# A change to a kernel

A Trainium2 kernel in Tile. Each change is traced through the code before it is run; then its result is given, and at the end why.

## The inputs

From the reference program:

~~~python
kernel_name = 'mk_decoder_postln_d2_seqx_r4_9e67c5'
~~~

The reference program's inputs, by name, type and shape:

~~~text
x: float32 [16, 128, 256]
ctx_1024: float32 [16, 128, 256]
fside_BxSxS2_0: float32 [16, 128, 128]
mask_SxS2_ik0: int32 [128, 128]
L0_attn_gate_norm_w: float32 [256]
L0_attn_gate_w: float32 [8, 256]
L0_attn_shared_gate_w: float32 [1024, 256]
L0_attn_shared_down_w: float32 [256, 512]
L0_attn_expert_gate_w: float32 [8, 1024, 256]
L0_attn_expert_down_w: float32 [8, 256, 512]
L0_xattn_Wq: float32 [256, 256]
L0_xattn_bq: float32 [256]
L0_xattn_Wk: float32 [256, 256]
L0_xattn_bk: float32 [256]
L0_xattn_Wv: float32 [256, 256]
L0_xattn_bv: float32 [256]
L0_xattn_Wo: float32 [256, 256]
L0_xattn_bo: float32 [256]
L0_xattn_distance_scaling: float32 []
L0_ffn_kernel: float32 [256, 256]
L0_ffn_bias: float32 [256]
L0_ffn_a: float32 [256, 16]
L0_ffn_b: float32 [16, 256]
L1_attn_norm_w: float32 [256]
L1_attn_in_proj_w: float32 [256, 1288]
L1_attn_conv_w: float32 [768, 4]
L1_attn_conv_b: float32 [768]
L1_attn_dt_bias: float32 [8]
L1_attn_A_log: float32 [8]
L1_attn_D: float32 [8]
L1_attn_ssm_norm_w: float32 [512]
L1_attn_out_proj_w: float32 [512, 256]
L1_attn_scorer_w1: float32 [256, 64]
L1_attn_scorer_w2: float32 [64, 1]
L1_attn_summ_w: float32 [256, 64]
L1_attn_q_w: float32 [256, 64]
L1_attn_k_w: float32 [64, 64]
L1_attn_v_w: float32 [64, 256]
L1_attn_gate_w: float32 [512, 256]
L1_xattn_W_q: float32 [256, 1024]
L1_xattn_W_k: float32 [256, 1024]
L1_xattn_W_v: float32 [256, 1024]
L1_xattn_W_o: float32 [1024, 256]
L1_ffn_gate_w: float32 [8, 256]
L1_ffn_w_gate: float32 [8, 1024, 256]
L1_ffn_w_up: float32 [8, 1024, 256]
L1_ffn_w_down: float32 [8, 256, 1024]
~~~

## The kernel

This version passes the check below. Parts that the changes do not touch are left out, as marked.

~~~python
from contextlib import ExitStack
from types import SimpleNamespace
import concourse.bass as bass
import concourse.tile as tile
from concourse import mybir
from concourse.masks import make_identity
F32 = mybir.dt.float32
F16 = mybir.dt.float16
BF16 = mybir.dt.bfloat16
I32 = mybir.dt.int32
U32 = mybir.dt.uint32
AF = mybir.ActivationFunctionType
# ... lines 13 to 17 left out
NB = 16
# ... lines 19 to 50 left out
    def new(self, pool, shape, dtype, tag, bufs=None):
        return pool.tile(shape, dtype, name=tag, tag=tag, bufs=bufs)
# ... lines 53 to 75 left out
    def transposed(self, ps, dst, tiles, tag, scale=None):
# ... lines 77 to 86 left out
NE = 8
# ... lines 88 to 92 left out
def stage0(K, early, ahead, late, late_dram, context):
    tc, nc = K.tc, K.nc
    x = K.x
    with ExitStack() as ctx:
        wp = ctx.enter_context(tc.tile_pool(name="s0_w", bufs=3))
        keep = ctx.enter_context(tc.tile_pool(name="s0_keep", bufs=1))
        work = ctx.enter_context(tc.tile_pool(name="s0_work", bufs=2))
        small = ctx.enter_context(tc.tile_pool(name="s0_small", bufs=4))
        dram = ctx.enter_context(tc.tile_pool(name="s0_dram", bufs=1, space=DRAM))
        ps = ctx.enter_context(tc.tile_pool(name="s0_ps", bufs=2, space=PSUM))
        ctx.enter_context(tc.manual_schedule())
        raw, made, held = {}, {}, {}
# ... lines 105 to 110 left out
        halves = [(what, i) for what in "kv" for i in range(2)]
# ... lines 112 to 124 left out
        xT = []
        for g in range(4):
            t = K.new(wp, [P, KD, 4 * P], F32, "q", bufs=5)
            nc.sync.dma_start(t, K.ins["xT"].rearrange("(k p) n -> p k n", p=P)[:, :, 4 * g * P:4 * (g + 1) * P])
            xT.append(t)
# ... lines 130 to 150 left out
        at = K.new(keep, [P, NE], F32, "at")
# ... lines 152 to 167 left out
        def weights(e):
# ... lines 169 to 175 left out
            back = K.new(small, [P, 2], F32, "w_back", bufs=10)
            made[e] = (q[0], q[1][:, 0, :].rearrange("p (k n) -> p k n", n=D), back)
# ... lines 178 to 190 left out
            def means():
                nc.vector.tensor_tensor(back, held[e], parts, ALU.mult)
                nc.vector.tensor_scalar(back, back, 1e-5, None, ALU.max)
                nc.vector.reciprocal(s, back)
# ... lines 195 to 230 left out
        def logits(g):
# ... lines 232 to 235 left out
            for k in range(KD):
                nc.tensor.matmul(
                    held["lgT"][32 * g:32 * g + 32, :], gwp[:, k, :], xT[g][:, k, :], start=(k == 0), stop=(k == KD - 1),
# ... lines 239 to 354 left out
        groups, tiles = [], []
# ... lines 356 to 405 left out
        pg, py, sg, h, pt, hT, po = {}, {}, {}, {}, {}, {}, {}
# ... lines 407 to 443 left out
        def turn(n):
            pt[n] = K.new(ps, [P, 4, P], F32, "ps_t")
            for k in range(4):
                nc.tensor.transpose(pt[n][:, k, :], h[n][:, k * P:(k + 1) * P], K.ident)
# ... lines 448 to 477 left out
        def out_of(bank, to, on_vector):
            t = K.new(work, [P, 512], F32, "kv", bufs=3)
# ... lines 480 to 559 left out
        for n in range(2, 9):
            job(n, next, route, None)
# ... lines 562 to 569 left out
        for n in range(N + 3):
# ... lines 571 to 588 left out
            if 0 < n <= N:
                turn(n - 1)
# ... lines 591 to 600 left out
            for f, args in jobs.get(n, ()):
# ... lines 602 to 609 left out
            if n >= 4:
                for tag in ("ps_k", "ps_g") if n + 2 >= N else ("ps_k",):
                    held["tag"] = tag
                    b = next(made_banks, None)
# ... lines 614 to 617 left out
        assert next(made_banks, None) is None
# ... lines 619 to 652 left out
        K.load(pool, n, [P, KD, D], rearr="(k p) n -> p k n", p=P)
# ... lines 654 to 656 left out
        K.load(pool, n, [P, KD], rearr="(k p) -> p k", p=P) for n in ("l0x_bq", "l0x_bk", "l0x_bv")
# ... lines 658 to 662 left out
def stage1(K, w, w2, ctxT, room, after_experts):
    tc, nc = K.tc, K.nc
    x = K.x
    with ExitStack() as ctx:
        keep = ctx.enter_context(tc.tile_pool(name="s1_keep", bufs=1))
        grp = ctx.enter_context(tc.tile_pool(name="s1_grp", bufs=2))
        work = ctx.enter_context(tc.tile_pool(name="s1_work", bufs=2))
        small = ctx.enter_context(tc.tile_pool(name="s1_small", bufs=4))
        ps = ctx.enter_context(tc.tile_pool(name="s1_ps", bufs=4, space=PSUM))
# ... lines 672 to 703 left out
        nc.vector.tensor_reduce(am, w2.kernel, AX.XY, ALU.max, apply_absolute_value=True)
# ... lines 705 to 712 left out
        s, pss, m, pt, ts, qT, xT = {}, {}, {}, {}, {}, {}, {}
        t, tT, pd, ri, po, oT, py, r, mv, rs, yT = ({} for _ in range(11))
# ... lines 715 to 730 left out
        def turn(g):
            xT[g] = K.new(grp, [P, KD, 512], F32, "xT")
            for k in range(KD):
                px = K.new(ps, [P, 512], F32, "ps_m")
                for i in range(4):
                    nc.tensor.transpose(px[:, i * P:(i + 1) * P], x[4 * g + i][:, k * P:(k + 1) * P], K.ident)
                yield px, xT[g][:, k, :], None
        def queries(g, c):
# ... lines 739 to 741 left out
            for k in range(KD):
                nc.tensor.matmul(pq, w.q[:, k, c * P:(c + 1) * P], xT[g][:, k, :], start=(k == 0), stop=(k == 1))
# ... lines 744 to 893 left out
        out_of(list(turn(0)))
        values(2)
        for c in range(KD):
            out_of(queries(0, c))
# ... lines 898 to 902 left out
        for n in range(NB + 4):
# ... lines 904 to 940 left out
            if prev:
                exp(n - 1, 1, range(6, 8))
                sums = added(n - 1)
                next(sums)
# ... lines 945 to 961 left out
            if prev:
                next(sums)
                next(sums)
                next(sums, None)
# ... lines 966 to 975 left out
            if g < 3 and i == 1:
                banks = list(turn(g + 1))
            elif g < 3 and i > 1:
                banks = list(queries(g + 1, i - 2))
# ... lines 980 to 1002 left out
    w.kernel = K.load(pool, "l0f_kernel", [P, KD, D], rearr="(k p) n -> p k n", p=P)
# ... lines 1004 to 1007 left out
SH = 8
# ... lines 1009 to 1014 left out
SLOTS = 50
# ... lines 1016 to 1055 left out
def ssm(K, w, m):
    tc, nc = K.tc, K.nc
    x = K.x
    with ExitStack() as ctx:
        grp = ctx.enter_context(tc.tile_pool(name="s3_grp", bufs=2))
        work = ctx.enter_context(tc.tile_pool(name="s3_work", bufs=2))
        small = ctx.enter_context(tc.tile_pool(name="s3_small", bufs=2))
        ps = ctx.enter_context(tc.tile_pool(name="s3_ps", bufs=2, space=PSUM))
# ... lines 1064 to 1099 left out
        W = [P, NB, SH]
        dt = K.new(grp, W, F32, "dt", bufs=1)
        da = K.new(grp, W, F32, "da", bufs=1)
        def steps():
# ... lines 1104 to 1117 left out
            v = K.new(small, W, F32, "v", bufs=1)
# ... lines 1119 to 1123 left out
            e = K.new(small, W, F32, "e", bufs=1)
            nc.scalar.activation(e, v, AF.Abs)
            nc.scalar.activation(e, e, AF.Exp, scale=-1.0)
            u = K.new(small, W, F32, "u", bufs=1)
            nc.vector.tensor_scalar(u, e, 1.0, None, ALU.add)
            lost = K.new(small, W, F32, "lost", bufs=1)
# ... lines 1130 to 1136 left out
            nc.vector.tensor_tensor(da, dt, w.a.unsqueeze(1).to_broadcast(W), ALU.mult)
# ... lines 1138 to 1229 left out
        def ranked(g):
            mine = slice(4 * g, 4 * g + 4)
            W = [P, 4, P]
            diag = K.new(work, W, F32, "acc")
            nc.vector.tensor_tensor(
                diag, K.ident.unsqueeze(1).to_broadcast(W), m.score[:, mine].unsqueeze(2).to_broadcast(W), ALU.mult,
            )
            prow = K.new(ps, W, F32, "ps_m", bufs=3)
# ... lines 1238 to 1244 left out
        def counted(g):
            mine = slice(4 * g, 4 * g + 4)
            W = [P, 4, P]
# ... lines 1248 to 1251 left out
            nc.vector.tensor_tensor(
                own, m.row[:, mine, :], m.key[:, mine].unsqueeze(2).to_broadcast(W), ALU.is_equal,
            )
            nc.vector.tensor_tensor(own, own, K.lower.unsqueeze(1).to_broadcast(W), ALU.mult)
# ... lines 1256 to 1278 left out
        for n in range(NB + 3):
# ... lines 1280 to 1301 left out
            if n > 2 and (n - 3) % 4 == 3:
                ranked((n - 3) // 4)
                for k in {6: (0,), 10: (1,), 18: (2, 3)}.get(n, ()):
                    counted(k)
def memory(K, w, m, kv):
    tc, nc = K.tc, K.nc
    x = K.x
    with ExitStack() as ctx:
        one = ctx.enter_context(tc.tile_pool(name="s3m_one", bufs=1, side="right"))
        work = ctx.enter_context(tc.tile_pool(name="s3m_work", bufs=2, side="right"))
        small = ctx.enter_context(tc.tile_pool(name="s3m_small", bufs=4, side="right"))
        ps = ctx.enter_context(tc.tile_pool(name="s3m_ps", bufs=2, space=PSUM))
        ctx.enter_context(tc.manual_schedule(engines={mybir.EngineType.PE}))
        parts = kv.parts(kv.ahead)
        def meanwhile(n):
            for _ in range(n):
                next(parts, None)
# ... lines 1319 to 1326 left out
        W = [P, NB // 2, SLOTS]
        for i in range(2):
            mine = slice(i * NB // 2, (i + 1) * NB // 2)
            ph = pick[:, mine, :]
            nc.vector.tensor_tensor(
                ph, iota.unsqueeze(1).to_broadcast(W), rank[:, mine].unsqueeze(2).to_broadcast(W), ALU.is_equal,
            )
            nc.vector.tensor_tensor(ph, ph, valid[:, mine].unsqueeze(2).to_broadcast(W), ALU.mult)
# ... lines 1335 to 1347 left out
        nc.tensor.matmul(ptot, K.ones, sums, start=True, stop=True)
# ... lines 1349 to 1352 left out
        some = K.new(small, [P, 1], F32, "some")
        nc.vector.tensor_scalar(some, count, 0.0, 0.5, ALU.is_gt, ALU.mult)
        nc.vector.tensor_tensor(cond, cond, some, ALU.mult)
# ... lines 1356 to 1363 left out
        H = [P, 8, SLOTS]
        for i in range(2):
            ph = prob[:, 8 * i:8 * i + 8, :]
            pl = K.new(ps, H, F32, "ps_m")
# ... lines 1368 to 1370 left out
            nc.vector.tensor_tensor(ph, pl, off.unsqueeze(1).to_broadcast(H), ALU.add)
            t = K.new(small, [P, 8], F32, "sm")
            nc.vector.tensor_reduce(t, ph, AX.X, ALU.max)
            nc.vector.tensor_tensor(ph, ph, t.unsqueeze(2).to_broadcast(H), ALU.subtract)
# ... lines 1375 to 1378 left out
            nc.vector.tensor_tensor(ph, ph, t.unsqueeze(2).to_broadcast(H), ALU.mult)
# ... lines 1380 to 1409 left out
        kv.rest = parts
# ... lines 1411 to 1430 left out
class Early4:
    def __init__(self, K, pool):
        self.K = K
        self.k, self.v = (
            {i: K.new(pool, [P, 4 * 2 * P], F32, f"{t}{i}") for i in range(2 * Context4.ahead, NB)} for t in "kv"
        )
    def banks(self, what, half, w, ctxT, new):
        nc, G = self.K.nc, Context4.G
        for g in range(Context4.ahead, NB // G):
            for i in range(2):
                b = G * g + i
                bank = new()
                if what == "k":
                    to = self.k[2 * g + half][:, 512 * i:512 * i + 512]
                    for j in range(2):
                        at = slice((2 * i + j) * P, (2 * i + j + 1) * P)
                        for k in range(KD):
                            nc.tensor.matmul(
                                bank[:, 2 * P * j:2 * P * (j + 1)], w[:, k, at], ctxT[:, k, G * g * P:G * (g + 1) * P],
# ... lines 1450 to 1458 left out
class Context4:
    G = 2
    ahead = 3
    def __init__(self, K, w, ctxT, ring, ps, early):
        self.K, self.w, self.ctxT, self.ring, self.ps, self.early = K, w, ctxT, ring, ps, early
# ... lines 1464 to 1472 left out
    def project(self, dst, wt, src, scale):
        K, nc = self.K, self.K.nc
        for c in range(0, NC, 2):
            pq = K.new(self.ps, [P, 2, self.G * P], F32, "ps_m")
# ... lines 1477 to 1486 left out
    def keys(self, g):
        n = self.G * P
# ... lines 1489 to 1491 left out
        K, nc = self.K, self.K.nc
# ... lines 1493 to 1503 left out
    def parts(self, pairs):
        for g in range(pairs):
            yield from self.keys(g)
            for i in range(self.G):
                yield from self.values(self.G * g + i)
def all_of(parts):
    for _ in parts:
        pass
def stage4(K, w, kv, r5, res):
    tc, nc = K.tc, K.nc
    x = K.x
    with ExitStack() as ctx:
        keep = ctx.enter_context(tc.tile_pool(name="s4_keep", bufs=1))
        grp = ctx.enter_context(tc.tile_pool(name="s4_grp", bufs=2))
        work = ctx.enter_context(tc.tile_pool(name="s4_work", bufs=2))
        small = ctx.enter_context(tc.tile_pool(name="s4_small", bufs=4))
        ps = ctx.enter_context(tc.tile_pool(name="s4_ps", bufs=2, space=PSUM))
# ... lines 1521 to 1524 left out
        G = kv.G
        xT, qT, s, m, t, pt, po, oT, py, r, mv, rs = ({} for _ in range(12))
        kT, v = kv.kT, kv.v
        def turn(g):
            xT[g] = K.new(grp, [P, KD, G * P], F32, "xT", bufs=1)
            px = K.new(kv.ps, [P, KD, G * P], F32, "ps_m")
            for k in range(KD):
                for i in range(G):
                    nc.tensor.transpose(px[:, k, i * P:(i + 1) * P], x[G * g + i][:, k * P:(k + 1) * P], K.ident)
            nc.scalar.copy(xT[g], px)
        def queries(g):
            qT[g] = [K.new(grp, [P, 4, 2 * P], F32, f"qT{j}") for j in range(2)]
            yield from kv.project(qT[g], w.q, xT[g], HK ** -0.5)
        def half(b, j):
            return s[b][:, 8 * j:8 * j + 8, :]
        def scores(b, j):
            g, at = divmod(b, G)
            mine = slice(at * P, at * P + P)
            if j == 0:
                s[b] = K.new(work, [P, NH, P], F32, "s")
            pss = K.new(ps, [P, 2, 4, P], F32, "ps_s")
            for c in range(4):
                for i in range(2):
                    rows = slice(64 * i, 64 * i + 64)
                    nc.tensor.matmul(
                        pss[:, i, c, :], qT[g][j][rows, c, mine], kT[g][j][rows, c, mine], start=True, stop=True,
                    )
            nc.vector.tensor_tensor(
                half(b, j), pss.rearrange("p r c k -> p (r c) k"), hide.unsqueeze(1).to_broadcast([P, 8, P]), ALU.add,
            )
            m[j] = K.new(small, [P, 8], F32, f"m{j}", bufs=2)
            nc.vector.tensor_reduce(m[j], half(b, j), AX.X, ALU.max, negate=True)
            t[j] = K.new(small, [P, 8], F32, f"t{j}", bufs=2)
        def exp(b, j, which):
            for i in which:
                at = half(b, j)[:, i, :]
                nc.scalar.activation(at, at, AF.Exp, bias=m[j][:, i:i + 1], accum_out=t[j][:, i:i + 1])
        def weighted(b, j):
            nc.vector.reciprocal(t[j], t[j])
            nc.gpsimd.tensor_tensor(half(b, j), half(b, j), t[j].unsqueeze(2).to_broadcast([P, 8, P]), ALU.mult)
        def turn_weights(b, i):
            pt[i] = K.new(ps, [P, 4, P], F32, "ps_t")
            for j in range(4):
                nc.tensor.transpose(pt[i][:, j, :], s[b][:, 4 * i + j, :], K.ident)
        def turned(b, i):
            (nc.vector.tensor_copy if i % 2 else nc.scalar.copy)(s[b][:, 4 * i:4 * i + 4, :], pt[i])
        def attend4(b, j):
            if j == 0:
                oT[b] = K.new(work, [P, NC, P], F32, "oT")
            po[j] = K.new(ps, [P, 4, P], F32, "ps_t")
            for c in range(4):
                for i in range(2):
                    nc.tensor.matmul(
                        po[j][64 * i:64 * i + 64, c, :], v[b][:, 2 * (4 * j + c) + i, :], s[b][:, 8 * j + 4 * i + c, :],
                        start=True, stop=True,
                    )
            nc.scalar.copy(oT[b][:, 4 * j:4 * j + 4, :], po[j])
        def product(b):
            py[b] = K.new(kv.ps, [P, D], F32, "ps_m")
            for c in range(NC):
                nc.tensor.matmul(py[b], oT[b][:, c, :], w.o[c // 4][:, c % 4, :], start=(c == 0), stop=(c == NC - 1))
        def residual(b):
            r[b] = K.new(work, [P, D], F32, "r")
            nc.vector.tensor_tensor(r[b], x[b], py[b], ALU.add)
            st = K.new(small, [P, 6], F32, "ln_st")
            nc.vector.bn_stats(st, r[b])
            mv[b] = K.new(small, [P, 2], F32, "ln_mv")
            nc.vector.bn_aggr(mv[b], st)
            rs[b] = K.new(small, [P, 1], F32, "ln_rs")
            K.rsqrt(small, rs[b], mv[b][:, 1:2], 1.0, 1e-5, "ln_t")
        def normed(b):
            nc.vector.tensor_scalar(x[b], r[b], mv[b][:, 0:1], rs[b], ALU.subtract, ALU.mult)
        asked = {}
        def some(held, at, make, n):
            if at not in held:
                held[at] = make(at)
            for _ in range(n):
                next(held[at])
                yield
        def fillers(n):
            if n < 2:
                for _ in range((3, 100)[n]):
# ... lines 1607 to 1615 stand in the diff
            if i == 0:
                hid.append(K.new(work, [P, NH, P], F32, "s").rearrange("p (c t) q -> p c (t q)", t=2))
            pss = K.new(ps, [P, 2, 2, H * TOK], F32, "ps_s")
            res.hidden(
                first, 0, range(2 * i, 2 * i + 2), slice(0, H * TOK), pss[:, 0], pss[:, 1], hid[0][:, 2 * i:2 * i + 2, :],
            )
        def first_down(g):
            pss = K.new(ps, [P, 2, 4, P], F32, "ps_s").rearrange("p i c q -> p (i c q)")
            y = K.new(work, [P, D], F32, "y5")
            res.down(first, 0, g, pss[:, :D], y, lambda c: hid[0][:, c, g * P:(g + 1) * P])
        hid = []
        turn(0)
        for _ in queries(0):
            pass
        turn(1)
        for n in range(NB):
            old, last = n > 0, n > 1
            g, i = divmod(n, G)
            parts = fillers(n)
            scores(n, 0)
            exp(n, 0, range(8))
# ... lines 1637 to 1645 stand in the diff
                r5.turn(n - 3, small, kv.ps)
            if i == 1 and g + 2 < NB // G:
                turn(g + 2)
            if n in (11, 12, 13):
                next(early, None)
            weighted(n, 0)
            exp(n, 1, range(0, 3))
            if old:
                turn_weights(n - 1, 0)
                turned(n - 1, 0)
            next(parts, None)
            if n in (11, 12):
                next(early)
            exp(n, 1, range(3, 6))
            if old:
                turn_weights(n - 1, 1)
# ... lines 1662 to 1667 stand in the diff
            exp(n, 1, range(6, 8))
            if old:
                turn_weights(n - 1, 2)
                turned(n - 1, 2)
            next(parts, None)
            if old:
# ... lines 1674 to 1679 stand in the diff
            all_of(parts)
            if old:
                attend4(n - 1, 1)
            if n == 12:
                next(early)
            if i == 1 and g + kv.ahead < NB // G:
                kv.fetch_keys(g + kv.ahead)
            if old and n - 1 + G * kv.ahead < NB:
                kv.fetch_values(n - 1 + G * kv.ahead)
            if n == 13:
                first = load5(
                    K, 0, lambda i, shape: K.new(kv.ring, [P, 4, 2 * P], F32, "ring").rearrange("p c n -> p (c n)")
                    if len(shape) == 2 else K.new(kv.ring, [P, 4, 2 * P], F32, "ring"),
                )
        b = NB - 1
        turn_weights(b, 0)
        turned(b, 0)
        product(b - 1)
        residual(b - 1)
        turn_weights(b, 1)
        turned(b, 1)
        r5.turn(b - 2, small, kv.ps)
        turn_weights(b, 2)
        turned(b, 2)
        normed(b - 1)
        first_hidden(0)
        turn_weights(b, 3)
        turned(b, 3)
        r5.gauge(b - 2, kv.ps)
        attend4(b, 0)
        r5.turn(b - 1, small, kv.ps)
        attend4(b, 1)
        first_hidden(1)
        product(b)
        residual(b)
        first_hidden(2)
        normed(b)
        r5.turn(b, small, kv.ps)
        r5.gauge(b - 1, kv.ps)
        r5.gauge(b, kv.ps)
        next(late)
        next(late)
        first_hidden(3)
        for _ in range(5):
            next(late)
        first_down(0)
# ... lines 1726 to 1732 stand in the diff
def load5(K, e, tile):
    w = SimpleNamespace()
    w.gate, w.up, w.down = [], [], []
    for i, (n, dst) in enumerate((("l1f_gateT", w.gate), ("l1f_upT", w.up))):
        for k in range(KD):
            t = tile(2 * i + k, [P, FI])
            K.nc.sync.dma_start(t, K.ins[n][e][k * P:(k + 1) * P, :])
            dst.append(t)
    for i in range(2):
        t = tile(4 + i, [P, 4, D])
        K.nc.sync.dma_start(t, K.ins["l1f_downT"][e].rearrange("(k p) n -> p k n", p=P)[:, 4 * i:4 * i + 4, :])
        w.down.append(t)
    return w
class Routes:
    def __init__(self, K, pool):
        self.K = K
        self.gw = K.load(pool, "l1f_gate_wT", [P, KD, NE], rearr="(k p) e -> p k e", p=P)
# ... lines 1750 to 1756 stand in the diff
        for k in range(KD):
            nc.tensor.transpose(pt[:, k, :], K.x[b][:, k * P:(k + 1) * P], K.ident)
        self.xT[b] = K.new(work, [P, KD, P], F32, "xT5", bufs=2)
        nc.scalar.copy(self.xT[b], pt)
    def gauge(self, b, ps):
        K, nc = self.K, self.K.nc
        pa = K.new(ps, [P, NE], F32, "ps_m")
        for k in range(KD):
            nc.tensor.matmul(pa, self.xT[b][:, k, :], self.gw[:, k, :], start=(k == 0), stop=(k == KD - 1))
        nc.vector.tensor_copy(self.aff[:, b, :], pa)
    def choose(self, a, e, work, ps):
        K, nc = self.K, self.K.nc
        n = (e - a) * NE
        aff = self.aff[:, a:e, :]
        W = [P, e - a, NE]
        t = K.new(work, W[:2], F32, f"sm{a}", bufs=2)
        nc.vector.tensor_reduce(t, aff, AX.X, ALU.max)
        nc.vector.tensor_tensor(aff, aff, t.unsqueeze(2).to_broadcast(W), ALU.subtract)
        nc.scalar.activation(aff, aff, AF.Exp)
        yield
        t = K.new(work, W[:2], F32, f"sm{a}", bufs=2)
        nc.vector.tensor_reduce(t, aff, AX.X, ALU.add)
        nc.vector.reciprocal(t, t)
        nc.vector.tensor_tensor(aff, aff, t.unsqueeze(2).to_broadcast(W), ALU.mult)
        yield
        pt = K.new(ps, [n, P], F32, "ps_m")
        nc.tensor.transpose(pt, aff.rearrange("p b e -> p (b e)"), K.ident)
        left = K.new(work, [P, P], F32, "left5", bufs=1)[:n]
        nc.vector.tensor_copy(left, pt)
        for _ in range(TOK // 8):
            yield
            best = K.new(work, [P, 8], F32, "best5", bufs=2)[:n]
            nc.vector.max(best, left)
            nc.vector.match_replace(left, best, left, -1.0)
        sel = K.new(work, [P, P], F32, "sel5", bufs=1)[:n]
        nc.vector.tensor_scalar(sel, left, 0.0, None, ALU.is_lt)
        nc.vector.tensor_tensor_scan(left, K.ones[:n, :], sel, 0.0, ALU.mult, ALU.add)
        nc.vector.tensor_tensor(left, left, sel, ALU.mult)
        nc.vector.tensor_scalar(left, left, 1.0, None, ALU.subtract)
        yield
        pt = K.new(ps, [P, n], F32, "ps_m")
        nc.tensor.transpose(pt, left, K.ident[:n, :n])
# ... lines 1799 to 1813 stand in the diff
        nc.scalar.copy(self.xin[:, :, :, b * TOK:(b + 1) * TOK], pg)
    def ways(self, g, work, ps, ring):
        K, nc = self.K, self.K.nc
        back = K.new(ring, [P, 4, 2 * P], F32, "half", bufs=4).rearrange("p i (j t) -> p i j t", j=2)
        self.back.append(back)
        for i in range(0, 4, 2):
            pb = K.new(ps, [P, 2, 2, P], F32, "ps_m")
            for j in range(2):
                b = 4 * g + i + j
                gated = K.new(work, [P, NE, TOK], F32, "gated", bufs=2)
                nc.gpsimd.tensor_tensor(
                    gated, self.hot(b, work), self.aff[:, b, :].unsqueeze(2).to_broadcast([P, NE, TOK]), ALU.mult,
                )
                for k in range(2):
                    nc.tensor.transpose(
                        pb[:, j, k, :], gated[:, 4 * k:4 * k + 4, :].rearrange("p e t -> p (e t)"), K.ident,
                    )
            nc.vector.tensor_copy(back[:, i:i + 2, :, :], pb)
class Results:
    def __init__(self, K, r, ring):
        self.K, self.r, self.ring = K, r, ring
    def hidden(self, w, e, chunks, cols, pg, pu, h):
        nc = self.K.nc
        for m, ps in ((w.gate, pg), (w.up, pu)):
            for j, c in enumerate(chunks):
                for k in range(KD):
                    nc.tensor.matmul(
                        ps[:, j, :], m[k][:, c * P:(c + 1) * P], self.r.xin[:, k, e, cols],
                        start=(k == 0), stop=(k == KD - 1),
                    )
        nc.scalar.activation(h, pg, AF.Silu)
        nc.vector.tensor_tensor(h, h, pu, ALU.mult)
    def down(self, w, e, g, pd, y, rows):
        K, nc = self.K, self.K.nc
        for c in range(FI // P):
            nc.tensor.matmul(pd, rows(c), w.down[c // 4][:, c % 4, :], start=(c == 0), stop=(c == FI // P - 1))
        nc.scalar.copy(y, pd)
        if e % 4 == 0:
            if g == 0:
                self.y = []
            self.y.append(K.new(self.ring, [P, 4, D], F32, "ring"))
        at = slice(e % 4 * TOK, e % 4 * TOK + TOK)
        for i in range(4):
            nc.sync.dma_start(self.y[g][at, i, :], y[i * TOK:i * TOK + TOK, :])
def stage5(K, r, res, wp, first, out, ring):
    tc, nc = K.tc, K.nc
    x = K.x
    with ExitStack() as ctx:
        work = ctx.enter_context(tc.tile_pool(name="s5_work", bufs=2))
        small = ctx.enter_context(tc.tile_pool(name="s5_small", bufs=4))
        ps = ctx.enter_context(tc.tile_pool(name="s5_ps", bufs=2, space=PSUM))
        def tile_of(i, shape):
            return K.new(wp, shape, F32, f"w5_{i}")
        weights = [first, load5(K, 1, tile_of)]
        for e in range(NE):
            w = weights[e]
            hid = []
            n = 2 if e == 0 else 1
            wide = NB * TOK // n
            for c in range(0, FI // P, n):
                pg, pu = (K.new(ps, [P, n, wide], F32, t) for t in ("ps_g", "ps_m"))
                h = K.new(work, [P, n, wide], F32, "h", bufs=12)
                res.hidden(w, e, range(c, c + n), slice(NB * TOK - wide, NB * TOK), pg, pu, h)
                hid += [h[:, j, :] for j in range(n)]
            if e + 2 < NE:
                weights.append(load5(K, e + 2, tile_of))
            for g in range(4 - 4 // n, 4):
                y = K.new(work, [P, D], F32, "y", bufs=4)
                at = (g - 4 + 4 // n) * P
                res.down(w, e, g, K.new(ps, [P, D], F32, "ps_y"), y, lambda c: hid[c][:, at:at + P])
            if e == 0:
                for g in range(4):
                    r.ways(g, small, ps, ring)
            if e % 4 < 3:
                continue
            for b in range(NB):
                g, i = divmod(b, 4)
                po = K.new(ps, [P, D], F32, "ps_o")
                nc.tensor.matmul(po, r.back[g][:, i, e // 4, :], res.y[g][:, i, :], start=True, stop=True)
                nc.vector.tensor_tensor(x[b], x[b], po, ALU.add)
# ... lines 1894 to 1897 left out
def decoder(tc, ins, out):
    with ExitStack() as ctx:
        K = Kernel(tc, ins, ctx)
        def pool(stack, name, **kw):
            return stack.enter_context(tc.tile_pool(name=name, **{"bufs": 1, **kw}))
        with ExitStack() as until4:
# ... lines 1904 to 1926 left out
            def between():
# ... lines 1928 to 1930 left out
                w.kv = Context4(K, w.four, w.ctxT, ring, ps, context)
                return w.kv
            with until3:
                stage3(K, w.three, between)
            r5 = Routes(K, pool(ctx, "routes"))
            res = Results(K, r5, w.kv.ring)
            first = stage4(K, w.four, w.kv, r5, res)
        p5 = pool(ctx, "w_5", bufs=2)
        stage5(K, r5, res, p5, first, out, w.kv.ring)
def layout(inputs):
# ... lines 1941 to 1945 left out
    a = {
        "x": i["x"],
        "xT": T(i["x"].reshape(tokens, D)),
# ... lines 1949 to 1991 left out
~~~

## The check

Each version is built for the chip and then run in the instruction-level simulator with its race detector on. The run must end, and the outputs must be finite and agree with the reference within bounds. A version can fail by a data race, a semaphore race, a deadlock, NaN or inf, wrong values, a read of memory that it has not written, or a refusal by the build. The simulator fills memory that was never written with NaN and refuses most reads of bytes that still belong to an earlier tile. Tile gives a tile its slot at its first write; tiles of one tag take their slots in the order in which the code first writes them, while other ready work may be reordered; a deadlock over slots is found when the kernel is built. The race detector takes semaphore waits and drains, with what follows from them, as order. Queue order serves between TensorE's matmuls and transposes, except in the row-tile case below; on another engine it does not order a compute instruction's write after an earlier compute instruction's read, whatever the distance. It also counts as data races, when nothing orders them, two engines on one PSUM bank and 32-partition quadrant, reads included; two matmuls from different row tiles of one tiling mode into one bank and quadrant; and two Pool instructions in which different Q7 cores both read or both write the same 16 partitions, the cores being counted from each operand's start partition. A wait on an engine's compute instruction covers its earlier compute instructions. Most reads of SBUF or PSUM bytes last written under another tensor's name are refused, padding included.

## Change 1, to the kernel above

~~~diff
--- before.py
+++ after.py
@@ -1607,9 +1607,10 @@
                     if next(kv.rest, kv) is kv:
                         break
                     yield
-            for b in {13: (0, 1), 14: (2, 3, 4, 5), 15: (6, 7)}.get(n, ()):
+            for b in taken.get(n, ()):
                 r5.take(b, small, kv.ps)
                 yield
+        taken = {13: (0, 1), 14: (2, 3, 4, 5), 15: (6, 7)}
         H = NB // 2
         early, late = r5.choose(0, H, small, kv.ps), r5.choose(H, NB, small, kv.ps)
         def first_hidden(i):
@@ -1637,9 +1638,10 @@
             if last:
                 product(n - 2)
                 residual(n - 2)
+            for b in taken.get(n, ()):
+                r5.want(b, small)
             scores(n, 1)
-            if g + 1 < NB // G:
-                all_of(some(asked, g + 1, queries, 2))
+            more = some(asked, g + 1, queries, 2) if g + 1 < NB // G else iter(())
             if last:
                 normed(n - 2)
             if n > 2:
@@ -1662,6 +1664,7 @@
                 turned(n - 1, 1)
             if n > 2:
                 r5.gauge(n - 3, kv.ps)
+            next(more, None)
             next(parts, None)
             if n in (11, 12):
                 next(early)
@@ -1674,6 +1677,7 @@
                 turn_weights(n - 1, 3)
                 turned(n - 1, 3)
             weighted(n, 1)
+            all_of(more)
             next(parts, None)
             if old:
                 attend4(n - 1, 0)
@@ -1726,7 +1730,10 @@
         first_down(1)
         all_of(late)
         for b in range(H, NB):
-            r5.take(b, small, kv.ps)
+            r5.want(b, small)
+            if b > H:
+                r5.take(b - 1, small, kv.ps)
+        r5.take(NB - 1, small, kv.ps)
     return first
 TOK = 32
 FI = 1024
@@ -1750,7 +1757,7 @@
         self.aff = K.new(pool, [P, NB, NE], F32, "aff")
         self.pos = K.new(pool, [P, NB, NE], F32, "pos")
         self.xin = K.new(pool, [P, KD, NE, NB * TOK], F32, "xin")
-        self.xT, self.back = {}, []
+        self.xT, self.back, self.hots = {}, [], {}
     def turn(self, b, work, ps):
         K, nc = self.K, self.K.nc
         pt = K.new(ps, [P, KD, P], F32, "ps_m")
@@ -1799,15 +1806,17 @@
         nc.vector.tensor_copy(self.pos[:, a:e, :].rearrange("p b e -> p (b e)"), pt)
     def hot(self, b, pool):
         K, W = self.K, [P, NE, TOK]
-        hot = K.new(pool, W, F32, "hot", bufs=2)
+        hot = K.new(pool, W, F32, "hot", bufs=4)
         K.nc.vector.tensor_tensor(
             hot, K.iota[:, :TOK].unsqueeze(1).to_broadcast(W), self.pos[:, b, :].unsqueeze(2).to_broadcast(W),
             ALU.is_equal,
         )
         return hot
+    def want(self, b, work):
+        self.hots[b] = self.hot(b, work)
     def take(self, b, work, ps):
         K, nc = self.K, self.K.nc
-        hot = self.hot(b, work)
+        hot = self.hots.pop(b)
         pg = K.new(ps, [P, KD, NE, TOK], F32, "ps_m")
         for k in range(KD):
             nc.tensor.matmul(pg[:, k, :, :], K.x[b][:, k * P:(k + 1) * P], hot, start=True, stop=True)
~~~

### Trace

1. The hunks in order.
- Hunk 1: the literal dict in `fillers` becomes the name `taken`, defined after `fillers`. It touches the calls `r5.take(b, small, kv.ps)` at n = 13, 14, 15.
- Hunk 2: adds `r5.want(b, small)` for `taken[n]` before `scores(n, 1)`. The immediate `all_of(some(asked, g + 1, queries, 2))` becomes a lazy generator `more`. It touches tags `hot` (pool `small`), `qT0`/`qT1` (pool `grp`), `ps_m` (`kv.ps`) and `xT`.
- Hunk 3: `next(more, None)` after `r5.gauge(n - 3, ...)`.
- Hunk 4: `all_of(more)` after `weighted(n, 1)`.
- Hunk 5: the tail loop writes `hot` for b just before `take(b - 1)`, plus a final `take(NB - 1)`.
- Hunk 6: new dict `self.hots`.
- Hunk 7: `hot` goes from `bufs=2` to `bufs=4`, shape [128, 8, 32] fp32; `want` is new; `take` pops from `self.hots`.

2. Names. `taken` is bound once, after `def fillers`; the generator body first runs inside the loop, so the closure resolves. Does every `pop(b)` find its key? In trip n the wants stand before the first `next(parts, None)`, and both use `taken.get(n, ())`. Trips 13, 14, 15 want and pop 0-1, 2-5, 6-7. The tail wants 8, wants 9, takes 8, ..., wants 15, takes 14, takes 15. Each key is set before it is popped.

3. The moved read. `hot` reads `self.pos[:, b, :]`. For b in 0..7 the writer is the last line of `choose(0, H)`: `nc.vector.tensor_copy(self.pos[:, a:e, :].rearrange(...), pt)`. `want(0)` now runs early in trip 13. Has `early` reached that line by then?

4. Yields in `choose`: one after the Exp (1), one after the normalisation (2), `TOK // 8` = 4 in the loop (3 to 6), one after `tensor_scalar(left, left, 1.0, None, ALU.subtract)` (7). The transpose and the `pos` write follow yield 7, so the 8th `next` executes them and ends the generator.

5. Calls to `next(early)` in program order.
- n = 11: `if n in (11, 12, 13): next(early, None)` is call 1. The `if n in (11, 12): next(early)` before `exp(n, 1, range(3, 6))` is call 2. The one in the context of hunk 4's neighbour, after `next(parts, None)` at old lines 1666-1667, is call 3.
- n = 12: the same three give calls 4, 5, 6; `if n == 12: next(early)` is call 7.
- n = 13: `next(early, None)` is call 8.
The count fits the passing code: calls 1 to 7 each reach a yield, the bare `next(early)` never raises, and only call 8 needs the `None` default. The two `if n in (11, 12)` sites are distinct: one precedes `exp(n, 1, range(3, 6))`, the other precedes `exp(n, 1, range(6, 8))`.

6. Order inside trip 13, new code: `scores(13, 0)`, `exp`, `product(11)`, `residual(11)`, then `want(0)`, `want(1)`, `scores(13, 1)`, `normed(11)`, `r5.turn(10)`, then `next(early, None)` (call 8, writes `pos[:, 0:8, :]`), `weighted`, ..., the first `next(parts, None)` (`take(0)`). In the old code `hot(0)` was traced inside `take(0)`, after call 8. In the new code `want(0)` and `want(1)` are traced before call 8.

7. Who writes `pos[:, 0, :]` before that read? `self.pos = K.new(pool, [P, NB, NE], F32, "pos")` allocates only. Lines 1750 to 1756 are printed in the diff context and hold no memset. `late` writes `pos[:, 8:16, :]` only, and is first advanced in the tail. No line writes `pos[:, 0:2, :]` before `want(0)`. Tile builds dependencies from the traced history: a read traced before a write gives write-after-read, so the `tensor_copy` into `pos` is made to wait for the two `is_equal` reads, and not the reverse. The read of `pos[:, 0, :]`, 8 fp32 on each of 128 partitions, therefore precedes the first write on every schedule.

8. What the read yields. `pos` has had no write at all at that point, so its bytes are either never written or still belong to an earlier tile; the pool `routes` opens after `until3` closes, so earlier stages' bytes are likely underneath. This read, if of bytes last written under another name, is refused by the simulator, and a read of memory not written is a listed failure. If the read went through with NaN, `is_equal` against `iota` would give 0.0 everywhere: `hot` for b = 0, 1 all zero, `xin[..., 0:64]` zero, and finite wrong outputs for blocks 0 and 1. The read itself comes first in either case. Since a tile gets its slot at its first write, the builder might object to a read of a slotless tile; the lines deciding that are not printed, and the Trainium skill does not say.

9. Later wants. Trip 14 wants 2..5 and trip 15 wants 6, 7, after call 8 has written `pos[:, 0:8, :]`; these are read-after-write. The tail wants 8..15 follow `all_of(late)`, which writes `pos[:, 8:16, :]`. Only b = 0 and 1 are affected.

10. Slots of `hot`, 4 of 8·32·4 = 1024 B. Trip 13 holds 2, both taken by `all_of(parts)`. Trip 14 holds 4 at once, equal to `bufs=4`; the slots of 0 and 1 are released by matmuls traced in trip 13. Trip 15 needs 2, released by takes 2, 3 of trip 14. The tail holds at most 2. No write waits on a later-traced reader. Growth is 2 KiB per partition in `s4_small` and 2 KiB in `s5_small` (through `ways`); the pool totals cannot be formed from the printed lines.

11. The deferred `more`. `some` yields after each `next(held[at])`, so `next(more, None)` runs one part of `project` and `all_of(more)` the second. Trips 2g and 2g + 1 give 4 parts for g + 1, finished before `scores(2g + 2, 0)` reads `qT[g + 1]`. For g = 7 `more` is empty. `qT` has 2 slots per tag: `qT[g + 1]` reuses the slot of `qT[g - 1]`, last read in trip 2g - 1.

12. `xT` has `bufs=1`. At i = 1, `turn(g + 2)` now writes `xT[g + 2]` before the last two parts of `queries(g + 1)`, which read `xT[g + 1]`. The argument `xT[g + 1]` is bound when the generator starts, so the data is the right tile. But `nc.scalar.copy(xT[g + 2], px)` needs the single slot, released only after matmuls traced later in the trip. `px` holds one `ps_m` slot meanwhile, and later `ps_m` tiles (`gauge`'s `pa`, then `pq`) must pass through the rest. Trip 1: `px` holds one; `pq` part 3 takes another, is evacuated, part 4 follows, `xT[1]` is released, the copy runs. With `bufs` of 2 or more and Tile free to reorder other ready work, the remaining `ps_m` tiles (`pa`, takes, `pq`) cycle through the free slot, none depending on `xT[g + 2]`; `first writes in tag order` holds as `px` is written first. The `bufs` of `kv.ps`, lines 1477-1486 and any manual schedule in lines 1521-1524 are left out. Under a schedule that pins ScalarE or all engines to program order, the copy would block the `exp` calls behind it, and a build-time deadlock would result. This stays possible, unproven.

13. Weighing. The read of `pos[:, 0:2, :]` before its first write (steps 4 to 8) is certain on every schedule and rests on printed lines. The `xT` slot cycle (step 12) would be met earlier, at build, but depends on lines left out, and the printed lines allow a schedule that resolves it. A refusal by the builder or a space overflow is not shown. The forecast is a failure at `want(0)` in trip 13 by a read of unwritten or foreign bytes.

Verdict before the run: it reads memory that it has not written, or goes out of bounds (chance of passing: 4 in 100).

### Result

The version deadlocked.

~~~text
DeadlockException: Deadlock detected!
Tile ps_m_7627 (needed by I-7628, InstMatmult from kernel.py::1480) is waiting for a slot of tag 'ps_m' (without tag= or offset=, a tile's tag is its name) of pool 'kv_ps' (bufs=2); all of that tag's slots are held by ps_m_7596, ps_m_7614.
Tile xT_7595 (needed by I-7601, InstTensorCopy from kernel.py::1534) is waiting for a slot of tag 'xT' (without tag= or offset=, a tile's tag is its name) of pool 's4_grp' (bufs=1); all of that tag's slots are held by xT_7477.
If the tiles on a line above must be live at the same time, raise bufs= for their tag or give some of them another tag.
  line 1997, in kernel: with tile.TileContext(nc) as tc:
~~~

## Trying a fix

Step 12 found it: `xT_7595` waits for `xT_7477`; `ps_m_7596` is the undrained `px`, and `ps_m_7627` belongs to `project`, with `ps_m_7614` holding the other slot. `turn(g + 2)` must follow `all_of(more)`. Steps 4 to 8 show a second fault: `want` must follow call 8.

~~~diff
--- before.py
+++ after.py
@@ -1639,6 +1639,4 @@
                 product(n - 2)
                 residual(n - 2)
-            for b in taken.get(n, ()):
-                r5.want(b, small)
             scores(n, 1)
             more = some(asked, g + 1, queries, 2) if g + 1 < NB // G else iter(())
@@ -1647,8 +1645,8 @@
             if n > 2:
                 r5.turn(n - 3, small, kv.ps)
-            if i == 1 and g + 2 < NB // G:
-                turn(g + 2)
             if n in (11, 12, 13):
                 next(early, None)
+            for b in taken.get(n, ()):
+                r5.want(b, small)
             weighted(n, 0)
             exp(n, 1, range(0, 3))
@@ -1679,4 +1677,6 @@
             weighted(n, 1)
             all_of(more)
+            if i == 1 and g + 2 < NB // G:
+                turn(g + 2)
             next(parts, None)
             if old:
~~~

All readers of `xT[g + 1]` now precede the copy into `xT[g + 2]`, which is still ready for the next trip's queries. Call 8 writes `pos` before `want(0)`, and each want still precedes its take. No buffer is added. The 2 KiB that `hot` grew by per pool and the left-out lines remain a risk, but the slot cycle and the early read are both closed. Chance of passing: 86 in 100.

The patched version passed the check.

The pass confirms that the reordered code builds and runs correctly in the simulator, though not on a chip; neither move was tested alone. It cures the slot cycle. For `turn(g + 2)`, "must follow" is too strong: a second `xT` slot is another possible repair, not tried here. The later `turn(g + 2)` gives up part of its lead. Wants for trips 14 and 15 also move behind `scores(n, 1)`, which the `pos` write did not require.

## Why change 1 failed

Tile gives a slot at the first write, in code order within a tag, as the check states. A tile that reuses a slot, with `bufs=1` the next tile of the tag, therefore has to be written in the code after the last reader of the slot's earlier tile, unless those readers can finish without anything that the waiting write holds or delays. Before the change, `all_of(some(asked, g + 1, queries, 2))` stood before `turn(g + 2)` and kept that order. For `pos` the rule is that a read traced before the first write finds no data; the old `take` built `hot` after call 8.

On a chip. The build stops while the instructions are being ordered, so no program exists and nothing reaches a chip.

The trace in hindsight. Step 12 found the cycle and then released it: "`pq` part 3 takes another, is evacuated, part 4 follows, `xT[1]` is released". It assumed that every later `ps_m` tile could be evacuated past the blocked `nc.scalar.copy(xT[g], px)`; whether a pinned order is what prevents this is not printed. Its list of the remaining `ps_m` tiles (`pa`, takes, `pq`) also left out the `kv.rest` parts that `fillers` runs in trip 1, the first of them before `next(more, None)`; `ps_m_7614`, numbered between `px` and the waiting tile, fits one of these. Step 13 went wrong in ranking: it granted that the cycle "would be met earlier, at build", yet placed a simulator fault first, though a failed build never reaches the simulator. The count in steps 4 to 6 holds (7 yields, `pos` written at call 8), and the patched version has no such early read; that fault alone was not run.

To carry over. When producer work is deferred into a lazy generator, check every tile it reads against the `bufs` of its tag: if the tile that reuses its slot is now written before the last reader, trace the slots that write holds in shared tags, and weigh such a build-time cycle ahead of faults met only in the run.
